# A change to a kernel

A Trainium2 kernel in raw Bass. Each change is traced through the code before it is run; then its result is given, and at the end why.

## The inputs

From the reference program:

~~~python
kernel_name = 'mk_conv_seq_d4_conv_nchw256_r4_854a8d'
~~~

The reference program's inputs, by name, type and shape:

~~~text
x: float32 [8, 64, 32, 32]
L0_conv_ln1_scale: float32 [64]
L0_conv_ln1_bias: float32 [64]
L0_conv_w_qkv: float32 [64, 192]
L0_conv_b_qkv: float32 [192]
L0_conv_w_proj: float32 [64, 64]
L0_conv_b_proj: float32 [64]
L0_conv_rel_bias_table: float32 [225, 8]
L0_conv_ln2_scale: float32 [64]
L0_conv_ln2_bias: float32 [64]
L0_conv_w_mlp1: float32 [64, 256]
L0_conv_b_mlp1: float32 [256]
L0_conv_w_mlp2: float32 [256, 64]
L0_conv_b_mlp2: float32 [64]
L1_conv_bias: float32 [64]
L1_conv_up_filter: float32 [12, 12]
L1_conv_down_filter: float32 [12, 12]
L2_conv_W_in: float32 [8, 32]
L2_conv_W_x: float32 [16, 33]
L2_conv_W_dt: float32 [1, 16]
L2_conv_b_dt: float32 [16]
L2_conv_A_logs: float32 [16, 16]
L2_conv_Ds: float32 [16]
L2_conv_W_out: float32 [16, 8]
L2_conv_gn_w: float32 [64]
L2_conv_gn_b: float32 [64]
L3_conv_ln_w: float32 [64]
L3_conv_ln_b: float32 [64]
L3_conv_skip_scale: float32 [1]
L3_conv_proj_w: float32 [64, 64]
L3_conv_proj_b: float32 [64]
L3_conv_in_w: float32 [64, 16]
L3_conv_conv_w: float32 [32, 1, 4]
L3_conv_conv_b: float32 [32]
L3_conv_xproj_w: float32 [36, 32]
L3_conv_dt_w: float32 [32, 4]
L3_conv_dt_b: float32 [32]
L3_conv_A_log: float32 [32, 16]
L3_conv_Dp: float32 [32]
L3_conv_out_w: float32 [16, 32]
L3_conv_fc1_w: float32 [256, 64]
L3_conv_fc1_b: float32 [256]
L3_conv_fc2_w: float32 [64, 256]
L3_conv_fc2_b: float32 [64]
~~~

## The kernel

This version passes the check below. Parts that the changes do not touch are left out, as marked.

~~~python
from contextlib import ExitStack
import numpy as np
import concourse.bass as bass
from concourse import mybir
F32 = mybir.dt.float32
F32R = mybir.dt.float32r
ALU = mybir.AluOpType
ACT = mybir.ActivationFunctionType
AX = mybir.AxisListType
ds = bass.ds
B, C, H, W = 8, 64, 32, 32
P = 128
# ... lines 13 to 16 left out
N = 512
# ... lines 18 to 49 left out
def wait(eng, sem, value):
    if isinstance(value, int) and value <= 0:
        return
    eng.wait_ge(sem, value)
def live(p, n):
    return not isinstance(p, int) or 0 <= p < n
# ... lines 56 to 177 left out
class Scope:
    def __init__(self, nc, ctx):
        self.nc, self.ctx = nc, ctx
    def sb(self, name, shape, dt=F32):
        return self.ctx.enter_context(self.nc.sbuf_tensor(name, shape, dt))
    def banks(self, name, n, shape=(P, N), dt=F32):
        return [self.ctx.enter_context(self.nc.psum_tensor(f"{name}{k}", list(shape), dt)) for k in range(n)]
    def sem(self, name):
        return self.nc.alloc_semaphore(name=name)
def fetch(nc, ctx, dram, groups, tag=""):
    m = Scope(nc, ctx)
    found = {}
    with nc.Block() as block:
        @block.sync
        def _(sp):
            for group in groups:
                at, width = layout(CONST[group])
                t, loaded = m.sb(f"k_{group}{tag}", [P, width]), m.sem(f"k_{group}{tag}_in")
# ... lines 196 to 198 left out
def layernorm(nc, consts, tag, src, dst, scale_name, bias_name, arrived=None):
    with ExitStack() as ctx:
# ... lines 201 to 205 left out
        centered, squared, var_done, logged, rstd_done, norm_done, out_done = (
            m.sem(tag + x) for x in ("centered", "squared", "var", "logged", "rstd", "norm", "out"))
# ... lines 208 to 240 left out
        def _(dve):
            dve.wait_ge(const_in, 16)
            for n in range(CHUNKS):
                dve.wait_ge(rstd_done, n + 1)
                dve.wait_ge(squared, n + 1)
                dve.tensor_tensor(normed[:, n % 2], center[n % DEEP][:], rstd[:, n % DEEP],
                                  ALU.mult).then_inc(norm_done, 1)
                dve.wait_ge(norm_done, n + 1)
                dve.tensor_scalar(dst[:, n * N:(n + 1) * N], normed[:, n % 2], c[scale_name], c[bias_name],
                                  ALU.mult, ALU.add).then_inc(out_done, 1)
# ... lines 251 to 255 left out
def mlp(nc, consts, tag, group, src, resid, dst, out=None):
    with ExitStack() as ctx:
# ... lines 258 to 262 left out
        hid_done, gelu_done, tot_done, bias_done, res_done, stored, w1_hi, w1_lo, hi_done, lo_done = (
            m.sem(tag + x) for x in ("hid", "gelu", "tot", "bias", "res", "stored", "w1hi", "w1lo", "hi", "lo"))
# ... lines 265 to 317 left out
        def _(dve):
            dve.wait_ge(w1_hi, 1)
            dve.tensor_tensor(w1[:, 1], c["w1"], w1[:, 0].bitcast(F32), ALU.subtract).then_inc(w1_lo, 1)
            dve.tensor_tensor(bias[:], c["b2"], c["l1b"], ALU.add).then_inc(bias_done, 1)
# ... lines 322 to 328 left out
            for n in range(CHUNKS + 1):
                if n + 1 < CHUNKS:
                    low(n + 1)
                if n >= 1:
# ... lines 333 to 335 left out
                    dve.scalar_tensor_tensor(out=dst[:, cols], in0=total[j % 2][:], scalar=bias[:, 0:1],
                                             in1=resid[:, cols], op0=ALU.add, op1=ALU.add).then_inc(res_done, 1)
def attention(nc, consts, dram, xn, x):
    with ExitStack() as ctx:
# ... lines 340 to 354 left out
        rel_in, bias_done, zeroed = (m.sem("a_" + x) for x in ("rel", "bias", "zeroed"))
        win_done, qk_done, v_done, q_out, k_out, v_out, y_done, x_done, mix_done = (
            m.sem("a_" + x) for x in ("win", "qk", "v", "qout", "kout", "vout", "y", "x", "mix"))
        keys_done, s_done, added, top_done, shifted, exp_done, sum_done, inv_done, norm_done, t_done, t_out, o_done = (
            m.sem("a_" + x) for x in ("keys", "s", "added", "top", "shifted", "exp", "sum", "inv", "norm", "t",
                                      "tout", "o"))
        R = WROW
        LAG_V, LAG_K, LAG_S, LAG_E, LAG_T, LAG_TO, LAG_O, LAG_Y = 3, 3, 4, 5, 7, 7, 8, 9
# ... lines 363 to 375 left out
        def _(act):
            act.preload_act_table_set("natural_log_exp_and_others")
            act.wait_ge(const_in, 16)
            def body(s, u):
# ... lines 380 to 386 left out
                p = s - LAG_E
                if live(p, PAIRS):
                    b = (u - LAG_E) % 2
# ... lines 390 to 399 left out
                p = s - LAG_Y
                if (u - LAG_Y) % R == R - 1 and live(p, PAIRS):
                    par = (u - LAG_Y) % UN // R
# ... lines 403 to 408 left out
        def _(pe):
            pe.wait_ge(const_in, 16)
            def body(s, u):
# ... lines 412 to 436 left out
                p = s - LAG_S
                if live(p, PAIRS):
                    b, w, par = (u - LAG_S) % 2, (u - LAG_S) % R, (u - LAG_S) % UN // R
# ... lines 440 to 460 left out
                p = s - LAG_Y
                if (u - LAG_Y) % R == R - 1 and live(p, PAIRS):
                    par = (u - LAG_Y) % UN // R
# ... lines 464 to 470 left out
        def _(dve):
# ... lines 472 to 476 left out
            def body(s, u):
                if u % R == 0 and live(s, PAIRS):
# ... lines 479 to 481 left out
                    for h in range(HALVES):
                        r = slice(h * C, (h + 1) * C)
                        dve.tensor_scalar(qs[r, par, :, h], ps_qk[r, 0:ROWCOLS].rearrange("p (w n) -> p w n", n=WIN),
                                          c["bq"][r], float(HD) ** -0.5, ALU.add, ALU.mult).then_inc(q_out, R // 2)
                    wait(dve, keys_done, s - R)
                    dve.tensor_scalar(ks[:, par], ps_qk[:, ROWCOLS:2 * ROWCOLS], c["bk"], None,
                                      ALU.add).then_inc(k_out, R)
                p = s - LAG_V
                if u % R == LAG_V and live(p, PAIRS):
# ... lines 491 to 495 left out
                    for k2 in range(2):
                        dve.tensor_tensor(vals[:, par, :, 2 * k2:2 * k2 + 2],
                                          v[:, :, None, 32 * k2:32 * k2 + 32].to_broadcast([P, R * HALVES, 2, 32]),
                                          mask[:, None].to_broadcast([P, R * HALVES, 2, 32]),
                                          ALU.mult).then_inc(v_out, R // 2)
                p = s - LAG_S
                if live(p, PAIRS):
                    b = (u - LAG_S) % 2
# ... lines 504 to 506 left out
                    dve.tensor_tensor(logit[:, b].rearrange("p a b -> p (a b)"), ps_s[b][:],
                                      bias[:].rearrange("p a b -> p (a b)"), ALU.add).then_inc(added, 1)
                    dve.wait_ge(added, p + 1)
                    dve.tensor_reduce(top[:, b], logit[:, b], AX.X, ALU.max).then_inc(top_done, 1)
                p = s - LAG_E
                if live(p, PAIRS):
                    b = (u - LAG_E) % 2
                    dve.wait_ge(exp_done, p + 1)
                    dve.tensor_reduce(total[:, b], prob[:, b], AX.X, ALU.add).then_inc(sum_done, 1)
# ... lines 516 to 518 left out
                p = s - LAG_Y
                if (u - LAG_Y) % R == R - 1 and live(p, PAIRS):
                    dve.wait_ge(y_done, p + 1)
                    cols = ds((p + 1 - R) * WIN, ROWCOLS)
                    dve.scalar_tensor_tensor(out=x[:, cols], in0=ps_y[:, 0:ROWCOLS], scalar=c["bp"], in1=x[:, cols],
                                             op0=ALU.add, op1=ALU.add).then_inc(x_done, R)
            skewed(dve, PAIRS, UN, PEEL, body)
        @block.gpsimd
        def _(pool):
            pool.memset(qs[:], 0.0).then_inc(zeroed, 1)
            pool.wait_ge(const_in, 16)
            def body(s, u):
                p = s - LAG_K
                if live(p, PAIRS):
# ... lines 533 to 535 left out
                    pool.tensor_tensor(keys[:, b],
                                       ks[:, par, None, w * WIN:(w + 1) * WIN].to_broadcast([P, HEADS, WIN]),
                                       c["kmask"][:, :, None].to_broadcast([P, HEADS, WIN]),
                                       ALU.mult).then_inc(keys_done, 1)
                p = s - LAG_S
                if live(p, PAIRS):
                    b = (u - LAG_S) % 2
# ... lines 543 to 545 left out
                p = s - LAG_E
                if live(p, PAIRS):
                    b = (u - LAG_E) % 2
                    pool.wait_ge(inv_done, p + 1)
                    wait(pool, t_done, p - 1)
                    pool.tensor_tensor(pnorm[:, b], prob[:, b], inv[:, b, :, None].to_broadcast([P, HEADS, WIN]),
                                       ALU.mult).then_inc(norm_done, 1)
            skewed(pool, PAIRS, UN, PEEL, body)
def antialiased(nc, consts, x, xt):
    with ExitStack() as ctx:
# ... lines 556 to 564 left out
        band_hi, band_lo, tp_done, pos_hi, tp_out, act_hi = (
            m.sem("f_" + t) for t in ("bandhi", "bandlo", "tp", "poshi", "tpout", "acthi"))
        up_done, lin_done, rect_done, clamped, act_done, acc_done, tile_done, back_done, x_done, tok_done, xt_done, split_done = (
            m.sem("f_" + t) for t in ("up", "lin", "rect", "clamped", "act", "acc", "tile", "back", "x", "tok", "xt", "split"))
# ... lines 569 to 573 left out
        def _(pe):
# ... lines 575 to 601 left out
            def back(t):
# ... lines 603 to 608 left out
                mm.then_inc(back_done, 1)
# ... lines 610 to 617 left out
            for j in range(UPB + LAG + 2):
# ... lines 619 to 623 left out
                if rest == 0 and 0 <= t < TILES:
                    back(t)
# ... lines 626 to 664 left out
        def _(dve):
            def put(t):
                dve.wait_ge(back_done, t + 1)
                dve.tensor_copy(x.rearrange("p (b t n) -> p t b n", b=BL, n=P)[:, t],
                                ps_t[0][:].rearrange("p (b n) -> p b n", b=BL)).then_inc(x_done, 1)
            for t in range(TILES):
                dve.wait_ge(pos_hi, t + 1)
                dve.tensor_tensor(pos[:, t, 1], ps_t[t % 2][:], pos[:, t, 0].bitcast(F32),
                                  ALU.subtract).then_inc(tp_out, 1)
            def low(j):
                dve.wait_ge(act_hi, j + 1)
                wait(dve, acc_done, j - 2)
                dve.tensor_tensor(act_parts[:, j % 3, 1], act_y[:, j % 2], act_parts[:, j % 3, 0].bitcast(F32),
                                  ALU.subtract).then_inc(act_done, 1)
            for j in range(UPB):
                dve.wait_ge(lin_done, j + 1)
                dve.scalar_tensor_tensor(out=rect[:, j % 2], in0=lin[:, j % 2], scalar=SLOPE, in1=lin[:, j % 2],
                                         op0=ALU.mult, op1=ALU.max).then_inc(rect_done, 1)
                dve.wait_ge(rect_done, j + 1)
                wait(dve, act_done, j - 1)
                dve.tensor_scalar(act_y[:, j % 2], rect[:, j % 2], CLAMP, -CLAMP, ALU.min,
                                  ALU.max).then_inc(clamped, 1)
                if j >= 1:
                    low(j - 1)
                t, rest = divmod(j - KM - LAG - 2, BLK)
                if rest == 0 and t >= 0:
                    put(t)
            low(UPB - 1)
            for t in range((UPB - 1 - KM - LAG - 2) // BLK + 1, TILES):
                put(t)
        @block.gpsimd
        def _(pool):
            for way in range(2):
                pool.wait_ge(band_hi, way + 1)
                pool.tensor_tensor(band_parts[:, way, 1], bands[way], band_parts[:, way, 0].bitcast(F32),
                                   ALU.subtract).then_inc(band_lo, 1)
STEPS = 64
UNROLL, PEEL = 8, 8
def selectors(nc, consts, selr, ysel):
    with ExitStack() as ctx:
        m = Scope(nc, ctx)
        c, const_in = consts["scan"]
        copied = m.sem("z_copied")
        block = ctx.enter_context(nc.Block())
        @block.vector
        def _(dve):
            dve.wait_ge(const_in, 16)
            dve.tensor_copy(selr[:, 0:16 * P], c["sel"]).then_inc(copied, 1)
            dve.tensor_copy(selr[:, 16 * P:], c["seln"]).then_inc(copied, 1)
            dve.tensor_copy(ysel[:], c["ysel"]).then_inc(copied, 1)
def prepare_a(m, tag, c, blocks_of_a):
    low, grown, neg = (m.sb(tag + t, [P, blocks_of_a]) for t in ("alow", "agrown", "aneg"))
    low_done, grown_done, neg_done = (m.sem(tag + t) for t in ("alowd", "agrownd", "anegd"))
    def on_vector(dve):
        dve.tensor_scalar(low[:], c["alog"], AMAX, None, ALU.min).then_inc(low_done, 1)
        dve.wait_ge(grown_done, 1)
        dve.tensor_scalar(neg[:], grown[:], -1.0, None, ALU.mult).then_inc(neg_done, 1)
    def on_scalar(act):
        act.wait_ge(low_done, 1)
        act.activation(grown[:], low[:], ACT.Exp).then_inc(grown_done, 1)
        act.wait_ge(neg_done, 1)
    return neg, on_vector, on_scalar
UNITS = 128
UNROLL2, PEEL2 = 16, 16
def skewed2(eng, body):
    for s in range(PEEL2):
        body(s, s)
    with eng.Fori(0, (UNITS - PEEL2) // UNROLL2) as r:
        for u in range(UNROLL2):
            body(r * UNROLL2 + (PEEL2 + u), u)
    for s in range(UNITS, UNITS + PEEL2):
        body(s, s % UNROLL2)
def scan2(nc, consts, x, xt, y, selr, ysel):
    with ExitStack() as ctx:
        m = Scope(nc, ctx)
        c, const_in = consts["l2"]
        NPX, PX = 2 * N // TOK, N // TOK
        wdt, bdt2, wskip = m.sb("s_wdtb", [P, P]), m.sb("s_bdt2", [P, 1]), m.sb("s_wskip", [P, HALVES, P])
        xp = m.sb("s_xp", [P, N])
        delta, du = m.sb("s_delta", [P, N]), m.sb("s_du", [P, N])
# ... lines 745 to 751 stand in the diff
        ready, zeroed = (m.sem("s_" + t) for t in ("ready", "zeroed"))
        xp_ps, xp_done, dt_ps, b_ps, c_ps, away_done, relu_done, ex_done, ln_done, grown_done, off_done, log_done, \
            delta_done, du_done = (m.sem("s_" + t) for t in (
                "xpps", "xpd", "dtps", "bps", "cps", "awayd", "relud", "exd", "lnd", "grownd", "offd", "logd",
                "deltad", "dud"))
        hi_d, hi_u, hi_b, hi_c, lo_d, lo_u, lo_b, lo_c = (
            m.sem("s_" + t) for t in ("hid", "hiu", "hib", "hic", "lod", "lou", "lob", "loc"))
        d_ps, fore_done, aft_done, u_rep, fed, ahead_done, back_done, summed, prod_done, b_rep, b_copied, c_rep, \
            c_copied, y_part, y_done = (m.sem("s_" + t) for t in (
# ... lines 761 to 767 stand in the diff
            return u // 8, u % 8 // 2, u % 2
        @block.tensor
        def _(pe):
            pe.wait_ge(ready, 4)
            def spread(bank, sel, parts):
                for part in range(2):
                    mm = pe.matmul(bank, selr[:, sel * P:(sel + 1) * P], parts[:, part], start=(part == 0),
                                   stop=(part == 1))
                return mm
            def body(s, u):
                k, par, gi = u % 8, u // 8, s - u % 8
                p, v = s - LAG_D, u - LAG_D
                if live(p, UNITS):
                    half, j, g = place(v)
                    if v % 8 == 0:
                        pe.wait_ge(lo_u, p + 8)
                    wait(pe, fed, p)
                    for i in range(2):
                        mm = spread(ps_u[:, i * N:(i + 1) * N], 2 * (2 * j + i) + g, parts_u[:, half])
                    mm.then_inc(u_rep, 1)
                    if v % 8 == 0:
                        pe.wait_ge(lo_d, p + 8)
                    wait(pe, fore_done, p)
                    wait(pe, aft_done, p)
                    for i in range(2):
                        mm = spread(ps_d[:, i * N:(i + 1) * N], 2 * (2 * j + i) + g, parts_d[:, half])
                    mm.then_inc(d_ps, 1)
                q, w = s - LAG_B, u - LAG_B
                def states(i):
                    half, j, second = place(w)
                    if w % 8 == second and i == 0:
                        pe.wait_ge((lo_b, lo_c)[second], q - second + 8)
                    if i == 1:
                        pe.wait_ge((b_copied, c_copied)[second], q - second + 1)
                    else:
                        if isinstance(q, int) and q == 0:
                            pe.wait_ge(lo_c, 8)
                        if 1 <= k <= 4 and live(s, UNITS):
                            pe.wait_ge((xp_done, relu_done, lo_b, lo_c)[k - 1], gi + 8)
                        if second:
                            pe.wait_ge(b_copied, q + 1)
                        else:
                            wait(pe, c_copied, q)
                    spread(ps_m[:], 16 + 2 * j + i, (parts_b, parts_c)[second][:, half]).then_inc(
                        (b_rep, c_rep)[second], 1)
                if live(q, UNITS):
                    states(0)
                o = s - LAG_Y
                if live(o, UNITS):
                    _, j, g = place(u - LAG_Y)
                    if (u - LAG_Y) % 8 == 0:
                        wait(pe, y_done, o)
                        off = 8 * o if isinstance(o, int) else o * 8
                        for h in range(HALVES):
                            px = x[:].rearrange("p (b n) -> p b n", n=HW)[:, :, ds(off, PX)]
                            pe.matmul(ps_y[:].rearrange("p (b h n) -> p h b n", h=HALVES, n=PX)[:, h], wskip[:, h], px,
                                      start=(h == 0), stop=False, skip_group_check=True)
                    pe.wait_ge(prod_done, o + 1)
                    terms = prod[:, (u - LAG_Y) % 2].rearrange("p (n t) -> p t n", t=TOK)
                    for odd in range(2):
                        for quad in range(4):
                            mm = pe.matmul(ps_y[quad * 32:(quad + 1) * 32, j * NPX:(j + 1) * NPX],
                                           ysel[:, (2 * odd + g) * 32:(2 * odd + g + 1) * 32],
                                           terms[:, 2 * quad + odd], start=False, stop=(odd == 1 and g == 1),
                                           tile_position=(0, quad * 32), skip_group_check=True)
                    mm.then_inc(y_part, 1)
                if live(q, UNITS):
                    states(1)
                if k < 4 and live(s, UNITS):
                    if live(q, UNITS):
                        if w % 2:
                            pe.wait_ge(c_copied, q + 1)
                        else:
                            pe.wait_ge(b_copied, q + 2)
                    if k == 0:
                        pe.matmul(ps_m[:], c["wxp"][:, par * P:(par + 1) * P], xt[:, ds((s - u) * 32, N)],
                                  start=True, stop=True).then_inc(xp_ps, 8)
                    if k == 1:
                        pe.wait_ge(xp_done, gi + 8)
                        pe.matmul(ps_m[:], wdt[:], xp[:], start=True, stop=True).then_inc(dt_ps, 8)
                    if k == 2:
                        pe.wait_ge(relu_done, gi + 8)
                        pe.matmul(ps_m[:], c["wb"], xp[:], start=True, stop=True).then_inc(b_ps, 8)
                    if k == 3:
                        pe.wait_ge(lo_b, gi + 8)
                        pe.matmul(ps_m[:], c["wc"], xp[:], start=True, stop=True).then_inc(c_ps, 8)
            skewed2(pe, body)
        @block.scalar
        def _(act):
            act.preload_act_table_set("natural_log_exp_and_others")
            a_on_scalar(act)
            act.wait_ge(zeroed, 2)
            def body(s, u):
                k, par, gi = u % 8, u // 8, s - u % 8
                o = s - LAG_E
                if (u - LAG_E) % 8 == 7 and live(o, UNITS):
                    act.wait_ge(y_part, o + 1)
                    off = (o - 7) * 8
                    act.activation(y[:].rearrange("p h (b n) -> p b h n", n=HW)[:, :, :, ds(off, PX)],
                                   ps_y[:].rearrange("p (b h n) -> p b h n", h=HALVES, n=PX),
                                   ACT.Copy).then_inc(y_done, 8)
                p, v = s - LAG_D, u - LAG_D
                q, w = s - LAG_B, u - LAG_B
                rates = ps_d[:].rearrange("p (n t) -> p n t", t=TOK)
                def states(i):
                    second, buf = w % 2, w % 4 // 2
                    if live(q, UNITS):
                        act.wait_ge((b_rep, c_rep)[second], q - second + i + 1)
                        if second:
                            wait(act, prod_done, q - 3)
                        else:
                            wait(act, fed, q - 2)
                        act.activation((bs, cs)[second][:, buf, i], ps_m[:],
                                       ACT.Copy).then_inc((b_copied, c_copied)[second], 1)
                if live(p, UNITS):
                    b, g = v % 2, place(v)[2]
                    act.wait_ge(d_ps, p + 1)
                    wait(act, ahead_done, p - 1)
                    act.activation(fore[:, b, :, 1:], rates[:, :, 1:], ACT.Exp,
                                   scale=aneg[:, g:g + 1]).then_inc(fore_done, 1)
                states(0)
                if live(p, UNITS):
                    wait(act, back_done, p - 1)
                    act.activation(aft[:, b, :, :TOK - 1], rates[:, :, :TOK - 1], ACT.Exp,
                                   scale=aneg[:, g:g + 1]).then_inc(aft_done, 1)
                states(1)
                if not live(s, UNITS):
                    return
                if k == 0:
                    act.wait_ge(xp_ps, gi + 8)
                    wait(act, c_ps, gi)
                    wait(act, du_done, gi)
                    act.activation(xp[:].rearrange("p (n t) -> p n t", t=TOK),
                                   ps_m[:].rearrange("p (t n) -> p n t", t=TOK), ACT.Copy).then_inc(xp_done, 8)
                if k == 1:
                    act.wait_ge(dt_ps, gi + 8)
                    wait(act, delta_done, gi)
                    act.activation(ex[:], ps_m[:], ACT.Abs, bias=bdt2[:, 0:1]).then_inc(away_done, 8)
                    act.activation(relu[:], ps_m[:], ACT.Relu, bias=bdt2[:, 0:1]).then_inc(relu_done, 8)
                    act.wait_ge(away_done, gi + 8)
                    act.activation(ex[:], ex[:], ACT.Exp, scale=-1.0).then_inc(ex_done, 8)
                    act.wait_ge(ex_done, gi + 8)
                    act.activation(ln[:], ex[:], ACT.Ln, bias=1.0).then_inc(ln_done, 8)
                if k == 2:
                    act.wait_ge(b_ps, gi + 8)
                    wait(act, b_rep, gi - 8)
                    act.activation(parts_b[:, par, 0], ps_m[:], ACT.Copy).then_inc(hi_b, 8)
                if k == 3:
                    act.wait_ge(c_ps, gi + 8)
                    wait(act, c_rep, gi - 8)
                    act.activation(parts_c[:, par, 0], ps_m[:], ACT.Copy).then_inc(hi_c, 8)
                if k == 4:
                    act.wait_ge(delta_done, gi + 8)
                    wait(act, d_ps, gi - 8)
                    act.activation(parts_d[:, par, 0], delta[:], ACT.Copy).then_inc(hi_d, 8)
                if k == 5:
                    act.wait_ge(du_done, gi + 8)
                    wait(act, u_rep, gi - 8)
                    act.activation(parts_u[:, par, 0], du[:], ACT.Copy).then_inc(hi_u, 8)
            skewed2(act, body)
        @block.vector
        def _(dve):
            dve.wait_ge(const_in, 16)
            dve.tensor_scalar(wdt[:], c["wdt"], c["wx0"], None, ALU.mult).then_inc(ready, 1)
            dve.tensor_scalar(bdt2[:], c["bdt"], 2.0, None, ALU.mult).then_inc(ready, 1)
            for h in range(HALVES):
                dve.scalar_tensor_tensor(out=wskip[:, h], in0=c["wxp"][:, h * P:(h + 1) * P], scalar=2.0,
                                         in1=c["dskrow"], op0=ALU.mult, op1=ALU.mult).then_inc(ready, 1)
            a_on_vector(dve)
            dve.wait_ge(zeroed, 2)
            def body(s, u):
                k, par, gi = u % 8, u // 8, s - u % 8
                p, v = s - LAG_A, u - LAG_A
                if live(p, UNITS):
                    b, buf = v % 2, v % 4 // 2
                    dve.wait_ge(u_rep, p + 1)
                    if v % 2 == 0:
                        dve.wait_ge(b_copied, p + 2)
                    wait(dve, back_done, p)
                    dve.tensor_tensor(feed[:], ps_u[:], bs[:, buf].rearrange("p i n -> p (i n)"),
                                      ALU.mult).then_inc(fed, 1)
                if k == 3 and live(s, UNITS):
                    dve.wait_ge(hi_b, gi + 8)
                    wait(dve, b_rep, gi - 8)
                    dve.tensor_tensor(parts_b[:, par, 1], ps_m[:], parts_b[:, par, 0].bitcast(F32),
                                      ALU.subtract).then_inc(lo_b, 8)
                if k == 4 and live(s, UNITS):
                    dve.wait_ge(hi_c, gi + 8)
                    wait(dve, c_rep, gi - 8)
                    dve.tensor_tensor(parts_c[:, par, 1], ps_m[:], parts_c[:, par, 0].bitcast(F32),
                                      ALU.subtract).then_inc(lo_c, 8)
                if live(p, UNITS):
# ... lines 960 to 969 stand in the diff
        @block.gpsimd
        def _(pool):
            for t in (fore, aft):
                pool.memset(t[:], 0.0).then_inc(zeroed, 1)
# ... lines 974 to 984 stand in the diff
                    pool.wait_ge(grown_done, gi + 8)
                    pool.wait_ge(ln_done, gi + 8)
                    pool.tensor_tensor(ex[:], ex[:], grown[:], ALU.subtract).then_inc(off_done, 8)
                if k == 3 and live(s, UNITS):
                    pool.wait_ge(off_done, gi + 8)
                    pool.tensor_tensor(ex[:], ln[:], ex[:], ALU.add).then_inc(log_done, 8)
                    pool.wait_ge(log_done, gi + 8)
                    pool.wait_ge(relu_done, gi + 8)
                    wait(pool, hi_d, gi)
                    wait(pool, lo_d, gi)
                    pool.tensor_tensor(delta[:], relu[:], ex[:], ALU.add).then_inc(delta_done, 8)
                if k == 4 and live(s, UNITS):
                    pool.wait_ge(delta_done, gi + 8)
                    pool.wait_ge(xp_done, gi + 8)
                    wait(pool, hi_u, gi)
                    wait(pool, lo_u, gi)
                    pool.tensor_tensor(du[:], delta[:], xp[:], ALU.mult).then_inc(du_done, 8)
                if k == 5 and live(s, UNITS):
                    pool.wait_ge(hi_d, gi + 8)
                    wait(pool, d_ps, gi - 8)
                    pool.tensor_tensor(parts_d[:, par, 1], delta[:], parts_d[:, par, 0].bitcast(F32),
                                       ALU.subtract).then_inc(lo_d, 8)
                if k == 6 and live(s, UNITS):
                    pool.wait_ge(hi_u, gi + 8)
                    wait(pool, u_rep, gi - 8)
                    pool.tensor_tensor(parts_u[:, par, 1], du[:], parts_u[:, par, 0].bitcast(F32),
# ... lines 1011 to 1021 stand in the diff
    with ExitStack() as ctx:
        m = Scope(nc, ctx)
        c, const_in = consts[group]
        gate, gated_y = m.sb(tag + "gate", [P, 2, N]), m.sb(tag + "gy", [P, 2, HALVES, N])
        ps_z, ps_o = m.banks(tag + "psz", 3), m.banks(tag + "pso", 2)
        z_done, gate_done, gy_done, o_done, dst_done = (
            m.sem(tag + t) for t in ("zd", "gated", "gyd", "od", "dstd"))
        block = ctx.enter_context(nc.Block())
        units = [(n, h) for n in range(CHUNKS) for h in range(HALVES)]
        @block.tensor
        def _(pe):
            pe.wait_ge(const_in, 16)
            for k in range(len(units) + 2):
                if k < len(units):
                    n, h = units[k]
                    wait(pe, gate_done, k - 2)
                    pe.matmul(ps_z[k % 3][:], c["wz"][:, h * P:(h + 1) * P], src[:, n * N:(n + 1) * N], start=True,
                              stop=True).then_inc(z_done, 1)
                if k >= 2 and k % 2 == 1:
                    n = k // 2 - 1
                    pe.wait_ge(gy_done, k - 1)
                    wait(pe, dst_done, n - 1)
                    for h in range(HALVES):
                        mm = pe.matmul(ps_o[n % 2][h * C:(h + 1) * C], c["wo"], gated_y[:, n % 2, h], start=True,
                                       stop=True, tile_position=(0, h * C))
                    mm.then_inc(o_done, 1)
        @block.scalar
        def _(act):
            for k in range(len(units)):
                act.wait_ge(z_done, k + 1)
                wait(act, gy_done, k - 1)
                act.activation(gate[:, k % 2], ps_z[k % 3][:], func).then_inc(gate_done, 1)
        @block.vector
        def _(dve):
            dve.wait_ge(const_in, 16)
            def finish(n):
                dve.wait_ge(o_done, n + 1)
                cols = slice(n * N, (n + 1) * N)
                if sums is None:
                    dve.scalar_tensor_tensor(out=dst[:, cols], in0=src[:, cols], scalar=c["skip"],
                                             in1=ps_o[n % 2][:], op0=ALU.mult, op1=ALU.add).then_inc(dst_done, 1)
                else:
                    dve.tensor_scalar(dst[:, cols], ps_o[n % 2][:], 1.0, 0.0, ALU.mult, ALU.add,
                                      accum_out=sums[:, n:n + 1]).then_inc(dst_done, 1)
            for k, (n, h) in enumerate(units):
                dve.wait_ge(gate_done, k + 1)
                wait(dve, o_done, n - 1)
                dve.tensor_tensor(gated_y[:, n % 2, h], y[:, h, n * N:(n + 1) * N], gate[:, k % 2],
                                  ALU.mult).then_inc(gy_done, 1)
                if h == 1 and n >= 1:
                    finish(n - 1)
            finish(CHUNKS - 1)
def groupnorm(nc, consts, src, sums, x):
    with ExitStack() as ctx:
        m = Scope(nc, ctx)
        c, const_in = consts["l2post"]
        spread, total, scaled = m.sb("g_spread", [P, HW]), m.sb("g_total", [P, BL]), m.sb("g_scaled", [P, 2, HW])
        means, square, lnv, rstd, gain, shift, offset = (m.sb("g_" + t, [P, BL]) for t in (
            "means", "square", "lnv", "rstd", "gain", "shift", "offset"))
        ps_m, ps_v = m.banks("g_psm", 1, (P, BL))[0], m.banks("g_psv", 1, (P, BL))[0]
        total_done, mean_ps, mean_done, square_done, var_ps, logged, rstd_done, gain_done, shift_done, \
            offset_done, scaled_done, x_done = (m.sem("g_" + t) for t in (
                "totald", "meanps", "meand", "squared", "varps", "logged", "rstdd", "gaind", "shiftd",
                "offsetd", "scaledd", "xd"))
        block = ctx.enter_context(nc.Block())
        @block.tensor
        def _(pe):
            pe.wait_ge(const_in, 16)
            pe.wait_ge(total_done, 1)
            pe.matmul(ps_m[:], c["gavg"], total[:], start=True, stop=True).then_inc(mean_ps, 1)
            pe.wait_ge(square_done, BL)
            pe.matmul(ps_v[:], c["gavg"], square[:], start=True, stop=True).then_inc(var_ps, 1)
        @block.scalar
        def _(act):
            act.preload_act_table_set("natural_log_exp_and_others")
            act.wait_ge(mean_done, 1)
            for bl in range(BL):
                wait(act, square_done, bl)
                act.activation(spread[:], src[:, bl * HW:(bl + 1) * HW], ACT.Square, bias=means[:, bl:bl + 1],
                               accum_out=square[:, bl:bl + 1]).then_inc(square_done, 1)
            act.wait_ge(var_ps, 1)
# ... lines 1103 to 1112 left out
        def _(dve):
            pairs = sums.rearrange("p (b k) -> p k b", k=HW // N)
            dve.tensor_tensor(total[:], pairs[:, 0], pairs[:, 1], ALU.add).then_inc(total_done, 1)
            dve.wait_ge(mean_ps, 1)
            dve.tensor_scalar(means[:], ps_m[:], -1.0 / HW, None, ALU.mult).then_inc(mean_done, 1)
            dve.wait_ge(const_in, 16)
            dve.wait_ge(rstd_done, 1)
            dve.tensor_scalar(gain[:], rstd[:], c["gnw"], None, ALU.mult).then_inc(gain_done, 1)
            dve.wait_ge(mean_done, 1)
            dve.wait_ge(gain_done, 1)
            dve.tensor_tensor(shift[:], means[:], gain[:], ALU.mult).then_inc(shift_done, 1)
            dve.wait_ge(shift_done, 1)
            dve.tensor_scalar(offset[:], shift[:], c["gnb"], None, ALU.add).then_inc(offset_done, 1)
            for bl in range(BL):
                dve.wait_ge(scaled_done, bl + 1)
                cols = slice(bl * HW, (bl + 1) * HW)
                dve.tensor_tensor(x[:, cols], x[:, cols], scaled[:, bl % 2], ALU.add).then_inc(x_done, 1)
def convolve3(nc, consts, xn, xc):
    with ExitStack() as ctx:
# ... lines 1132 to 1137 left out
        folded_done, w_hi, w_lo, zeroed, hi_done, lo_done, conv_done, silu_done = (
            m.sem("c_" + t) for t in ("foldedd", "whi", "wlo", "zeroed", "hi", "lo", "convd", "silud"))
# ... lines 1140 to 1144 left out
        def _(pe):
            pe.wait_ge(w_lo, 1)
            pe.wait_ge(zeroed, 1)
            for u, (n, h) in enumerate(units):
# ... lines 1149 to 1151 left out
                for back in range(taps):
                    for part in range(2):
                        mm = pe.matmul(banks[u % 4][:], w[:, part, taps - 1 - back],
                                       parts[:, h, bl, at - back:at - back + N], start=(back == 0 and part == 0),
                                       stop=(back == taps - 1 and part == 1))
# ... lines 1157 to 1173 left out
        def _(dve):
            dve.wait_ge(const_in, 16)
            for k in range(taps):
                dve.tensor_tensor(folded[:, k], c["wxi"], c["convw"][:, k * P:(k + 1) * P],
                                  ALU.mult).then_inc(folded_done, 1)
# ... lines 1179 to 1185 left out
def project3(nc, consts, src, x, out, resid):
    with ExitStack() as ctx:
# ... lines 1188 to 1190 left out
        proj_done, out_done, resid_done = (m.sem("j_" + t) for t in ("projd", "outd", "residd"))
# ... lines 1192 to 1200 left out
        def _(dve):
            dve.wait_ge(const_in, 16)
            for n in range(CHUNKS):
                cols = slice(n * N, (n + 1) * N)
                dve.wait_ge(proj_done, n + 1)
                dve.scalar_tensor_tensor(out=out[:, cols], in0=banks[n % 3][:], scalar=c["pjb"], in1=x[:, cols],
                                         op0=ALU.add, op1=ALU.add).then_inc(out_done, 1)
        @block.gpsimd
        def _(pool):
            for n in range(CHUNKS):
                cols = slice(n * N, (n + 1) * N)
                pool.wait_ge(out_done, n + 1)
                pool.tensor_tensor(resid[:, cols], out[:, cols], x[:, cols], ALU.add).then_inc(resid_done, 1)
def scan3(nc, consts, xc, selr, ysel):
    with ExitStack() as ctx:
# ... lines 1216 to 1221 left out
        decay, feed = m.sb("r_decay", [P, 2, Q4, N]), m.sb("r_feed", [P, Q4, N])
        state, prod = m.sb("r_state", [P, 2, Q4, N]), m.sb("r_prod", [P, 2, Q4, N])
        carry = m.sb("r_carry", [P, Q4, Q4])
        bs, cs = m.sb("r_bs", [P, 2, Q4, N]), m.sb("r_cs", [P, 2, Q4, N])
        ps_bc, ps_dt, ps_y, ps_s = (m.banks("r_p" + t, 1)[0] for t in ("bc", "dt", "y", "s"))
        ps_d, ps_u = m.banks("r_pd", 2), m.banks("r_pu", 2)
        w_ps, w_done = (m.sem("r_" + t) for t in ("wps", "wd"))
        dt_ps, bc_ps, away_done, relu_done, ex_done, one_done, ln_done, lost_done, rest_done, delta_done, \
            du_done = (m.sem("r_" + t) for t in (
                "dtps", "bcps", "awayd", "relud", "exd", "oned", "lnd", "lostd", "restd", "deltad", "dud"))
        hi_d, hi_u, hi_bc, lo_d, lo_u, lo_bc = (m.sem("r_" + t) for t in ("hid", "hiu", "hibc", "lod", "lou", "lobc"))
        d_ps, decayed, u_rep, fed, scanned, multiplied, b_rep, c_rep, b_copied, c_copied, carried, y_part, y_done = (
            m.sem("r_" + t) for t in ("dps", "decayed", "urep", "fed", "scanned", "mult", "brepd", "crepd", "bcop",
                                      "ccop", "carried", "ypart", "ydone"))
        aneg, a_on_vector, a_on_scalar = prepare_a(m, "r_", c, 4)
        LAG_B, LAG_D, LAG_U, LAG_Y = 2, 5, 6, 7
# ... lines 1238 to 1244 left out
        def _(pe):
# ... lines 1246 to 1253 left out
            def body(s, u):
# ... lines 1255 to 1261 left out
                def decays(qs):
                    p, v = s - LAG_D, u - LAG_D
                    if not live(p, STEPS):
                        return
                    for q in qs:
# ... lines 1267 to 1269 left out
                        spread(ps_d[q % 2], 4 * q + v % 4, DT, v % UNROLL // 4).then_inc(d_ps, 1)
                def states(which):
                    p, v = s - LAG_B, u - LAG_B
# ... lines 1273 to 1278 left out
                    else:
                        pe.wait_ge(b_copied, p + 1)
                    spread(ps_s, 16 + 2 * (v % 4) + which, BC, v % UNROLL // 4).then_inc((b_rep, c_rep)[which], 1)
                def inputs(qs, p, v):
                    if not live(p, STEPS):
                        return
                    for q in qs:
                        if v % 4 == 0 and q == 0:
                            pe.wait_ge(lo_u, p + 4)
                        wait(pe, fed, 4 * p + q - 1)
                        spread(ps_u[q % 2], 4 * q + v % 4, DU, v % UNROLL // 4).then_inc(u_rep, 1)
# ... lines 1290 to 1297 left out
                p, v = s - LAG_Y, u - LAG_Y
                if live(p, STEPS):
# ... lines 1300 to 1302 left out
                    for q in range(Q4):
                        mm = pe.matmul(ps_y[q * 32:(q + 1) * 32], ysel[:, v % 4 * 32:(v % 4 + 1) * 32],
                                       prod[:, v % 2, q], start=(v % 4 == 0), stop=(v % 4 == 3),
# ... lines 1306 to 1309 left out
        def _(act):
# ... lines 1311 to 1315 left out
            def body(s, u):
# ... lines 1317 to 1325 left out
                if u % 4 == 1 and live(s, STEPS):
                    act.wait_ge(bc_ps, gi + 4)
                    wait(act, c_rep, gi - 4)
# ... lines 1329 to 1333 left out
                if u % 4 == 3 and live(s, STEPS):
                    act.wait_ge(delta_done, gi + 4)
                    wait(act, d_ps, 4 * (gi - 4))
                    act.activation(parts[:, par, DT, 0], delta[:], ACT.Copy).then_inc(hi_d, 4)
                if u % 4 == 0 and live(s - 4, STEPS):
                    act.wait_ge(du_done, s)
                    wait(act, u_rep, 4 * (s - 7))
                    act.activation(parts[:, 1 - par, DU, 0], du[:], ACT.Copy).then_inc(hi_u, 4)
                def decays(qs):
                    p, v = s - LAG_D, u - LAG_D
                    if not live(p, STEPS):
                        return
                    for q in qs:
                        act.wait_ge(d_ps, 4 * p + q + 1)
# ... lines 1348 to 1350 left out
                def states(which):
                    p, v = s - LAG_B, u - LAG_B
                    if not live(p, STEPS):
                        return
                    act.wait_ge((b_rep, c_rep)[which], p + 1)
                    wait(act, (fed, multiplied)[which], 4 * (p - 5) + v % 4 + 1)
                    act.activation((bs, cs)[which][:, v % UNROLL // 4, v % 4], ps_s[:],
                                   ACT.Copy).then_inc((b_copied, c_copied)[which], 1)
# ... lines 1359 to 1365 left out
        def _(dve):
            dve.wait_ge(const_in, 16)
            a_on_vector(dve)
            def body(s, u):
                p, v = s - LAG_U, u - LAG_U
                if live(p, STEPS):
                    b, g, lc = v % 2, v % 4, v % UNROLL // 4
                    def inflow(q):
                        dve.wait_ge(u_rep, 4 * p + q + 1)
                        if g == 0:
                            dve.wait_ge(b_copied, p + q + 1)
                        wait(dve, scanned, 4 * (p - 1) + q + 1)
                        dve.tensor_tensor(feed[:, q], ps_u[q % 2][:], bs[:, lc, q], ALU.mult).then_inc(fed, 1)
                    def scan(q):
                        dve.wait_ge(decayed, 4 * p + q + 1)
                        dve.wait_ge(fed, 4 * p + q + 1)
# ... lines 1382 to 1387 left out
                        dve.tensor_tensor_scan(state[:, b, q], decay[:, b, q], feed[:, q], start, ALU.mult,
                                               ALU.add).then_inc(scanned, 1)
# ... lines 1390 to 1400 left out
                p, v = s - LAG_Y, u - LAG_Y
                if v % 4 == 3 and live(p, STEPS):
# ... lines 1403 to 1405 left out
                    dve.scalar_tensor_tensor(out=xc[:, cols], in0=xc[:, cols], scalar=c["dp"], in1=ps_y[:],
                                             op0=ALU.mult, op1=ALU.add).then_inc(y_done, 4)
                if u % 4 == 0 and live(s - 4, STEPS):
                    dve.wait_ge(hi_u, s)
                    wait(dve, u_rep, 4 * (s - 7))
# ... lines 1411 to 1415 left out
                if u % 4 == 1:
                    dve.wait_ge(ex_done, gi + 4)
                    wait(dve, ln_done, gi)
                    dve.tensor_scalar(one[:], ex[:], 1.0, None, ALU.add).then_inc(one_done, 4)
                    dve.wait_ge(one_done, gi + 4)
                    wait(dve, rest_done, gi)
                    dve.scalar_tensor_tensor(out=lost[:], in0=one[:], scalar=-1.0, in1=ex[:], op0=ALU.add,
                                             op1=ALU.subtract).then_inc(lost_done, 4)
                    dve.wait_ge(hi_bc, gi + 4)
                    wait(dve, c_rep, gi - 4)
                    dve.tensor_tensor(parts[:, par, BC, 1], ps_bc[:], parts[:, par, BC, 0].bitcast(F32),
                                      ALU.subtract).then_inc(lo_bc, 4)
                if u % 4 == 3:
                    dve.wait_ge(hi_d, gi + 4)
                    wait(dve, d_ps, 4 * (gi - 4))
# ... lines 1431 to 1434 left out
        def _(pool):
            def body(s, u):
                par, gi = u // 4, s - u % 4
                if u % 4 == 2 and live(s, STEPS):
# ... lines 1439 to 1445 left out
                    pool.tensor_tensor(delta[:], relu[:], rest[:], ALU.add).then_inc(delta_done, 4)
                if u % 4 == 3 and live(s, STEPS):
# ... lines 1448 to 1450 left out
                    pool.tensor_tensor(du[:], delta[:], xc[:, columns(gi, u - u % 4)], ALU.mult).then_inc(du_done, 4)
                p, v = s - LAG_U, u - LAG_U
                if live(p, STEPS):
                    wait(pool, y_part, p - 1)
                    for q in range(Q4):
# ... lines 1456 to 1458 left out
                        pool.tensor_tensor(prod[:, v % 2, q], state[:, v % 2, q], cs[:, v % UNROLL // 4, q],
                                           ALU.mult).then_inc(multiplied, 1)
            skewed(pool, STEPS, UNROLL, PEEL, body)
def load(nc, m, dram, x):
    arrived = [m.sem(f"x_in{bl}") for bl in range(BL)]
# ... lines 1464 to 1531 left out
~~~

## The check

Each version is built for the chip and then run in the instruction-level simulator with its race detector on. The run must end, and the outputs must be finite and agree with the reference within bounds. A version can fail by a data race, a semaphore race, a deadlock, NaN or inf, wrong values, a read of memory that it has not written, or a refusal by the build. The simulator fills memory that was never written with NaN and refuses most reads of bytes that still belong to an earlier tile. The race detector takes semaphore waits and drains, with what follows from them, as order. Queue order serves between TensorE's matmuls and transposes, except in the row-tile case below; on another engine it does not order a compute instruction's write after an earlier compute instruction's read, whatever the distance. It also counts as data races, when nothing orders them, two engines on one PSUM bank and 32-partition quadrant, reads included; two matmuls from different row tiles of one tiling mode into one bank and quadrant; and two Pool instructions in which different Q7 cores both read or both write the same 16 partitions, the cores being counted from each operand's start partition. A wait on an engine's compute instruction covers its earlier compute instructions. Most reads of SBUF or PSUM bytes last written under another tensor's name are refused, padding included.

## Change 1, to the kernel above

~~~diff
--- before.py
+++ after.py
@@ -745,7 +745,8 @@
         relu, ex, ln, grown = (m.sb("s_" + t, [P, N]) for t in ("relu", "ex", "ln", "grown"))
         parts_b, parts_c, parts_d, parts_u = (m.sb("s_parts" + t, [P, 2, 2, N], F32R) for t in "bcdu")
         fore, aft = m.sb("s_fore", [P, 2, NPX, TOK]), m.sb("s_aft", [P, 2, NPX, TOK])
-        ahead, back, prod = (m.sb("s_" + t, [P, 2, 2 * N]) for t in ("ahead", "back", "prod"))
+        ahead = m.sb("s_ahead", [P, 4, 2 * N])
+        back, prod = (m.sb("s_" + t, [P, 2, 2 * N]) for t in ("back", "prod"))
         bs, cs = m.sb("s_bs", [P, 2, 2, N]), m.sb("s_cs", [P, 2, 2, N])
         ps_d, ps_u, feed = (m.banks("s_p" + t, 1, (P, 2 * N))[0] for t in ("d", "u", "feed"))
         ps_m, ps_y = (m.banks("s_p" + t, 1)[0] for t in "my")
@@ -761,7 +762,7 @@
                 "dps", "fored", "aftd", "urep", "fed", "aheadd", "backd", "summed", "prodd", "brepd", "bcop",
                 "crepd", "ccop", "ypart", "ydone"))
         aneg, a_on_vector, a_on_scalar = prepare_a(m, "s_", c, 2)
-        LAG_B, LAG_D, LAG_A, LAG_P, LAG_Y, LAG_E = 6, 7, 8, 9, 10, 11
+        LAG_B, LAG_D, LAG_A, LAG_S, LAG_P, LAG_Y, LAG_E = 6, 7, 8, 9, 10, 11, 12
         block = ctx.enter_context(nc.Block())
         def place(u):
             u %= UNROLL2
@@ -960,10 +961,10 @@
                     f, a = fore[:, b].rearrange("p n t -> p (n t)"), aft[:, b].rearrange("p n t -> p (n t)")
                     dve.wait_ge(fed, p + 1)
                     dve.wait_ge(fore_done, p + 1)
-                    wait(dve, prod_done, p - 1)
-                    dve.tensor_tensor_scan(ahead[:, b], f, feed[:], 0.0, ALU.mult, ALU.add).then_inc(ahead_done, 1)
+                    wait(dve, prod_done, p - 3)
+                    dve.tensor_tensor_scan(ahead[:, v % 4], f, feed[:], 0.0, ALU.mult, ALU.add).then_inc(ahead_done, 1)
                     dve.wait_ge(aft_done, p + 1)
-                    wait(dve, summed, p - 1)
+                    wait(dve, summed, 16 * (p - 1))
                     dve.tensor_tensor_scan(back[:, b, ::-1], a[:, ::-1], feed[:, ::-1], 0.0, ALU.mult,
                                            ALU.add).then_inc(back_done, 1)
             skewed2(dve, body)
@@ -974,11 +975,11 @@
             def body(s, u):
                 k, par, gi = u % 8, u // 8, s - u % 8
                 p, v = s - LAG_P, u - LAG_P
-                if live(p, UNITS):
-                    b = v % 2
-                    pool.wait_ge(ahead_done, p + 1)
-                    pool.wait_ge(back_done, p + 1)
-                    pool.tensor_tensor(ahead[:, b], ahead[:, b], back[:, b], ALU.add).then_inc(summed, 1)
+                f, z = s - LAG_S, u - LAG_S
+                if live(f, UNITS):
+                    pool.wait_ge(ahead_done, f + 1)
+                    pool.wait_ge(back_done, f + 1)
+                    pool.dma_start(ahead[:, z % 4], back[:, z % 2], accum_op=ALU.add).then_inc(summed, 16)
                 if k == 2 and live(s, UNITS):
                     pool.wait_ge(ex_done, gi + 8)
                     pool.tensor_scalar(grown[:], ex[:], 1.0, -1.0, ALU.add, ALU.add).then_inc(grown_done, 8)
@@ -1011,11 +1012,12 @@
                                        ALU.subtract).then_inc(lo_u, 8)
                 if live(p, UNITS):
                     buf = v % 4 // 2
-                    pool.wait_ge(summed, p + 1)
+                    b = v % 2
+                    pool.wait_ge(summed, 16 * p + 16)
                     if v % 2 == 0:
                         pool.wait_ge(c_copied, p + 2)
                     wait(pool, y_part, p - 1)
-                    pool.tensor_tensor(prod[:, b], ahead[:, b], cs[:, buf].rearrange("p i n -> p (i n)"),
+                    pool.tensor_tensor(prod[:, b], ahead[:, v % 4], cs[:, buf].rearrange("p i n -> p (i n)"),
                                        ALU.mult).then_inc(prod_done, 1)
             skewed2(pool, body)
 def gated(nc, consts, tag, group, src, y, func, dst, sums=None):
~~~

### Trace

1. Hunks in order.
   - `ahead` becomes `[P, 4, 2 * N]` (16 KiB per partition, was 8); `back` and `prod` keep two slots.
   - The lags gain `LAG_S = 9`; `LAG_P` becomes 10, `LAG_Y` 11, `LAG_E` 12.
   - On VectorE the forward scan writes `ahead[:, v % 4]` after `prod_done >= p - 3`, and the backward scan waits for `summed >= 16 * (p - 1)`.
   - On Pool the in-place add becomes `pool.dma_start(ahead[:, z % 4], back[:, z % 2], accum_op=ALU.add).then_inc(summed, 16)` at lag 9.
   - The product waits for `summed >= 16 * p + 16` and reads `ahead[:, v % 4]`.

2. Space and operands. Growth is 8 KiB per partition. The outer tensors and constant groups alive here are declared in omitted lines, so no total can be formed. The DMA is SBUF to SBUF, fp32 to fp32, issued from Pool. The Trainium skill's DMA page gives per-element accumulate to the gpsimd path only, so the issuer is right. Both access patterns have 128 partitions outermost and contiguous rows, and no destination element is named twice. PSUM is not touched.

3. Slots of `ahead`. Unit 0 uses slot 0 and unit 4 reuses it. At unit 4 VectorE waits for `prod_done >= 1`, which is the product of unit 0. At unit 20 it waits for 17, the product of unit 16. `UNROLL2 = 16` is a multiple of 4, so `v % 4`, `z % 4` and the unit number mod 4 agree: at s = 25, u = 9, the DMA has f = 16, z = 0, slot 0, and VectorE wrote unit 16 at s = 24 with v = 0, slot 0. The product at s = 26 has v = 0. The indices close.

4. Who writes `ahead` before the DMA reads it? `pool.wait_ge(ahead_done, f + 1)` covers the forward scan, and `pool.wait_ge(back_done, f + 1)` covers the source. The accumulate's initial read is therefore ordered.

5. Do the larger lags fit the peel? The largest is 12, below `PEEL2 = 16`. Inside the loop the smallest s is 16, giving a smallest unit of 4, so no negative unit is run. In the tail, s = 139 handles o = 127 at `LAG_E`, within the last s of 143. This closes.

6. Could the later product deadlock ScalarE? At w odd ScalarE waits for `prod_done >= q - 3`, the product of unit q - 4, which Pool now issues at step q + 6, the same step as ScalarE. With q = 9, s = 15: Pool must first issue DMA 6, which waits for VectorE unit 6 (its step 14). It then waits for `summed`, for `c_copied` 7 when unit 5 were even (it is odd, so none; unit 4 asked for 6, from ScalarE step 11), and for `y_part >= 4`, PE unit 3 at step 14. Pool's k blocks at a step depend on ScalarE's k blocks of earlier steps: `hi_d` in block 5 comes from block 4, and `hi_u` in block 6 from block 5. No edge returns to ScalarE step 15. PE's `c_copied` wait in `states(1)` then clears too.

7. Output side. At s = 19 ScalarE handles o = 7 and waits for `y_part >= 8`, from PE step 18. PE at s = 19 has o = 8 and waits for `y_done >= 8`, which that activation supplies. `ps_y` is then rewritten only after the copy. The `cs` slot is protected: `prod_done >= q - 3` covers unit q - 4, its last reader. `prod` keeps `wait(pool, y_part, p - 1)`, unit p - 2. These close.

8. Now `summed`. The old increment came from a Pool instruction; now it comes from a DMA. Take s = 10 on Pool. DMA 0 was issued at s = 9. At s = 10 Pool first passes `ahead_done >= 2` and `back_done >= 2` and issues DMA 1. Only later in the same body does it reach `pool.wait_ge(summed, 16 * p + 16)` with p = 0, that is `summed >= 16`. Both DMA 0 and DMA 1 have been issued by then, each adding 16. Question: does anything make DMA 0 finish before DMA 1 starts?

9. The candidates are the waits in front of DMA 1. `back_done >= 2` comes from VectorE unit 1, whose own wait is `wait(dve, summed, 16 * (p - 1))` with value 0, skipped. So nothing covers DMA 0. For a middle unit, f = 40: `back_done >= 41` implies that VectorE unit 40 passed `summed >= 16 * 39`, which at best covers DMAs 0 to 38. DMA 39 remains unordered with DMA 40. The product wait for unit 39 is for 640 and sits after DMA 40's issue. The product of unit 38, whose wait is for 624, stands before DMA 40's issue and also does not cover DMA 39.

10. Does queue order help? The DMA page of the Trainium skill says that the engines finish independently, each posting a +1, that DMAs through one queue are not ordered in their writes, and that two in-flight DMAs sharing one semaphore let the wait for 16·(k+1) pass before DMA k has landed. So `summed >= 16` can be met by, say, 10 increments of DMA 0 and 6 of DMA 1. The product could then read partitions of `ahead` slot 0 that lack the accumulate. This is the semaphore form of the fault: different increments can satisfy the same wait.

11. The VectorE wait has the same shape. At unit p = 2 it waits for `summed >= 16` before overwriting `back` slot 0. DMA 1 needs only VectorE unit 1 and may already be issued, so its increments can stand in for DMA 0's, while DMA 0 still reads `back` slot 0. At p = 41 the value is 640 with DMAs 39 and 40 both possibly in flight.

12. Last trips. At s = 136, DMA 127 is issued and the wait for p = 126 is 2032 with two DMAs outstanding. At s = 137 f = 128 is not live, and the wait for 2048 is the whole total, so only that one is unambiguous.

13. Weighing. Indices, slot counts, lags and progress hold. The fault is the shared `summed` semaphore with two accumulating DMAs in flight, first met by the waits for 16. On Pool the second issue precedes the wait in program order on every unit but the last, so the two increments are unordered on every schedule. Any data race on `ahead` or `back` follows from the same ambiguous wait. A semaphore race is the forecast; a report as a data race is the nearest alternative, and the unformed space total leaves a small chance of a refusal.

Verdict before the run: it fails with a semaphore race (chance of passing: 12 in 100).

### Result

The version failed with a semaphore race.

~~~text
SemaphoreRace: DVE (I-5524) waits for semaphore $141 s_summed >= 16, which can be met by Pool (I-5950) (incremented it to 16) and also by Pool (I-5953) (incremented it to 32): on hardware the wait may pass after either.
~~~

## Trying a fix

Steps 8 to 11 found it: the message is step 11's VectorE wait at unit 2, `s_summed >= 16`, which Pool's DMA 0 (I-5950, to 16) or DMA 1 (I-5953, to 32) may meet. Each `back` slot needs its own count, for Pool's product wait too.

~~~diff
--- before.py
+++ after.py
@@ -762,4 +762,5 @@
                 "dps", "fored", "aftd", "urep", "fed", "aheadd", "backd", "summed", "prodd", "brepd", "bcop",
                 "crepd", "ccop", "ypart", "ydone"))
+        summed = (summed, m.sem("s_summedodd"))
         aneg, a_on_vector, a_on_scalar = prepare_a(m, "s_", c, 2)
         LAG_B, LAG_D, LAG_A, LAG_S, LAG_P, LAG_Y, LAG_E = 6, 7, 8, 9, 10, 11, 12
@@ -965,5 +966,5 @@
                     dve.tensor_tensor_scan(ahead[:, v % 4], f, feed[:], 0.0, ALU.mult, ALU.add).then_inc(ahead_done, 1)
                     dve.wait_ge(aft_done, p + 1)
-                    wait(dve, summed, 16 * (p - 1))
+                    wait(dve, summed[b], 8 * (p - b))
                     dve.tensor_tensor_scan(back[:, b, ::-1], a[:, ::-1], feed[:, ::-1], 0.0, ALU.mult,
                                            ALU.add).then_inc(back_done, 1)
@@ -980,5 +981,5 @@
                     pool.wait_ge(ahead_done, f + 1)
                     pool.wait_ge(back_done, f + 1)
-                    pool.dma_start(ahead[:, z % 4], back[:, z % 2], accum_op=ALU.add).then_inc(summed, 16)
+                    pool.dma_start(ahead[:, z % 4], back[:, z % 2], accum_op=ALU.add).then_inc(summed[z % 2], 16)
                 if k == 2 and live(s, UNITS):
                     pool.wait_ge(ex_done, gi + 8)
@@ -1014,5 +1015,5 @@
                     buf = v % 4 // 2
                     b = v % 2
-                    pool.wait_ge(summed, 16 * p + 16)
+                    pool.wait_ge(summed[b], 8 * (p - b) + 16)
                     if v % 2 == 0:
                         pool.wait_ge(c_copied, p + 2)
~~~

DMA p is the next increment on its parity's semaphore after DMA p - 2. It needs `back_done >= p + 1`, behind VectorE's wait for DMA p - 2, and follows Pool's product wait for p - 2 in program order. The values 8 * (p - b) and that plus 16 count exactly those DMAs, and 128 units end at 1024 each. One more semaphore and a fault hidden behind the first message are the remaining risks; both look small. Chance of passing: 87 in 100.

The patched version passed the check.

The run confirms that splitting the count by parity ends the semaphore race, that the build takes one more semaphore, and that no second fault shows in the check; it was not run on a chip. The patch cures the fault: neighbouring DMAs may still be in flight together, and nothing of the change is given up. The message named only the VectorE wait, so the Pool wait's hunk, needed by the code, is not proven alone.

## Why change 1 failed

The rule, from the message, is that a wait is refused when different increments can meet it. An increment it does not count is safe if ordered after the wait, or after the counted increments. Before the change, each increment of `summed` came from a Pool add, one instruction adding 1. Adds on that one engine count in order, so `p - 1` named the add of unit p - 2.

A chip would be exposed too (not run): the Trainium skill's DMA page says the engines of one DMA finish independently and reports stale partitions when two DMAs in flight share a semaphore. The backward scan could overwrite `back` while DMA 0 still reads it.

The trace in hindsight. The forecast was right. Steps 8 to 10 decided it by showing that nothing orders DMA 0 before DMA 1, and step 11 names the reported waiter. The recount agrees: 640 and 624 at units 39 and 38, 2032 and 2048 at the end, and the slots at s = 24 to 26. The runs settle that the build accepts the accumulating DMA and the space, which steps 2 and 13 left open because the outer tensors are in omitted lines. The same ambiguity at the Pool wait for `16 * p + 16` is not named by the message; the patched version has it no longer, since its Pool wait is per parity. Its pass also bears out steps 3 and 5 to 7 on slots, lags and progress, which it keeps.

To carry over. When a compute instruction is replaced by a DMA that keeps one counting semaphore, check for each wait whether the next DMA on that semaphore can be issued before the wait is met. If it can, and nothing orders it after the DMAs that the wait counts, the count does not name a transfer. One semaphore per slot in flight cures it, with the wait ahead of that slot's next issue. So does a wait that holds the next DMA on the shared semaphore until the counted ones are done, but then the two are not in flight together.
